# A change to a kernel

A Trainium2 kernel in raw Bass. Each change is traced through the code before it is run; then its result is given, and at the end why.

## The kernel

This version passes the check below.

~~~python
from contextlib import ExitStack
import concourse.bass as bass
from concourse import mybir
ALU = mybir.AluOpType
ACT = mybir.ActivationFunctionType
AX_X = mybir.AxisListType.X
F32 = mybir.dt.float32
F32R = mybir.dt.float32r
P = 128
BLOCK = 512
LN_EPS = 1e-5
LR = 0.01
WD = 0.01
MAX_ALR = 0.1
ADAM_EPS = 1e-8
def widths(D, E, HF):
    packs = []
    for names in ((("Wk", D), ("Wv", D), ("W1", D), ("Wlr", D), ("blr", 1), ("vectors", 7 + E * HF // D)),
                  (("W2", D), ("W2T", D), ("Wq", D), ("rW", E), ("rb", E), ("b2", D))):
        pack, first = {}, 0
        for name, width in names:
            pack[name] = (first, width)
            first += width
        packs.append((pack, first))
    return packs
def memory_and_experts(nc, x, early, late, fW1, fW2, out):
    B, S, D = x.shape
    E, H, HF = fW1.shape
    N = B * S
    T = N // P
    NB = N // BLOCK
    TB = BLOCK // P
    C = HF // P
    assert D == P and H == P and T == NB * TB
    UB = E * C
    STEPS = NB * E
    PIECES = 4
    GRAD_SCALE = 2.0 * MAX_ALR / D
    x_v = x.rearrange("b s d -> (b s) d").rearrange("(p t) d -> p t d", p=P)
    out_v = out.rearrange("b s d -> (b s) d").rearrange("(p t) d -> p t d", p=P)
    with ExitStack() as ctx:
        def sb(name, shape, dt=F32):
            return ctx.enter_context(nc.sbuf_tensor(name, shape, dt))
        def sem(name):
            return ctx.enter_context(nc.semaphore(name))
        bank = [ctx.enter_context(nc.psum_tensor(f"bank{i}", [P, BLOCK], F32)) for i in range(8)]
        x_tok = sb("x_tok", [P, T, D])
        xn_tok = sb("xn_tok", [P, T, D])
        x1_tok = xn_tok
        xnT = sb("xnT", [P, N])
        kT = sb("kT", [P, N])
        vT = sb("vT", [P, N])
        sig1 = sb("sig1", [P, N])
        s1 = sb("s1", [P, N])
        h1T = sb("h1T", [P, N])
        sig2 = sb("sig2", [P, N])
        s2 = sb("s2", [P, N])
        alrT = sb("alrT", [P, N])
        qT = sb("qT", [P, N])
        k_tok = sb("k_tok", [P, T, D])
        h1_tok = sb("h1_tok", [P, T, D])
        dz2_tok = kT[:].rearrange("p (t d) -> p t d", d=D)
        dz1_tok = h1T[:].rearrange("p (t d) -> p t d", d=D)
        hvT, dh1T = vT, vT
        dpT = alrT
        u2T, dz2T = sig2, sig2
        d2T = sig2
        u1T, dz1T = sig1, sig1
        d1T = s1
        r_sig1, r_h1T, r_sig2, rT = s1, xnT, s2, vT
        zT = alrT
        zt_tok = h1_tok
        z_hi = sb("z_hi", [P, N], F32R)
        z_lo = sb("z_lo", [P, N], F32R)
        fW_raw = sb("fW_raw", [P, E * HF])
        fW1_hi = sb("fW1_hi", [P, E * HF], F32R)
        fW1_lo = sb("fW1_lo", [P, E * HF], F32R)
        fW2_sb = sb("fW2_sb", [P, E * C * H])
        wT = sb("wT", [TB * E, NB * P])
        b2_diag = sb("b2_diag", [TB * E, BLOCK])
        def buffers(*tensors):
            return [tensor[:, i * BLOCK:(i + 1) * BLOCK] for tensor in tensors for i in range(NB)]
        g_buf = buffers(sig1, h1T, k_tok[:].rearrange("p t d -> p (t d)"))
        G_RING = len(g_buf)
        y_tok = xnT[:].rearrange("p (t d) -> p t d", d=D)
        ident = sb("ident", [P, P])
        (early_at, early_width), (late_at, late_width) = widths(D, E, HF)
        early_sb = sb("early_sb", [P, early_width])
        late_sb = sb("late_sb", [P, late_width])
        def part(pack, at, name):
            first, width = at[name]
            return pack[:, first:first + width]
        wk_sb, wv_sb, w1_sb, wlr_b, blr_b, cols = (part(early_sb, early_at, n) for n in early_at)
        w2_sb, w2T_sb, wq_sb, rw_sb, rb_b, _ = (part(late_sb, late_at, n) for n in late_at)
        BK, BQ, BV, B1, B2, G, BB, FB1 = range(8)
        w1n, w2n = sb("w1n", [P, P]), sb("w2n", [P, P])
        adam_tmp = sb("adam_tmp", [P, 2, P])
        gb = sb("gb", [P, 2, NB])
        gbs = sb("gbs", [P, 2])
        gb_tmp = sb("gb_tmp", [P, 2])
        bn = sb("bn", [P, 2])
        stats = sb("stats", [P, T, 6])
        LX, LR_, L1, LZ, LY = range(5)
        mv = sb("mv", [P, 5, T, 2])
        vpe = sb("vpe", [P, 5, T])
        rstd = sb("rstd", [P, 5, T])
        shift = sb("shift", [P, 2, T])
        minus_half = sb("minus_half", [P, TB])
        ramp = sb("ramp", [P, TB, E])
        lg, ex, pr, eq, oh1, oh2 = (kT[:, i * T * E:(i + 1) * T * E].rearrange("p (t e) -> p t e", e=E)
                                    for i in range(6))
        w_tok = sb("w_tok", [P, T, E])
        red = kT[:, 6 * T * E:7 * T * E].rearrange("p (i t) -> p i t", t=T)
        x_in = [sem(f"x_in{i}") for i in range(NB)]
        early_in, late_in, fw1_in, fw2_in = (sem(n) for n in ("early_in", "late_in", "fw1_in", "fw2_in"))
        out_done = sem("out_done")
        zeroed, ident_ready, half_ready, table_ready, ramp_ready = (sem(n) for n in (
            "zeroed", "ident_ready", "half_ready", "table_ready", "ramp_ready"))
        b2_zeroed, b2_in, fw_hi_done, fw_lo_done = (sem(n) for n in (
            "b2_zeroed", "b2_in", "fw_hi_done", "fw_lo_done"))
        dve_step = sem("dve_step")
        vpe_ready = [sem(f"vpe_ready{i}") for i in range(5)]
        rstd_ready = [sem(f"rstd_ready{i}") for i in range(5)]
        xn_ready, k_mm, kT_ready, v_mm, vT_ready, z1_mm, sig1_ready = (sem(n) for n in (
            "xn_ready", "k_mm", "kT_ready", "v_mm", "vT_ready", "z1_mm", "sig1_ready"))
        s1_done, h1_done, hv_done, alr_mm, alr_ready, z2_mm, sig2_ready, s2_done = (sem(n) for n in (
            "s1_done", "h1_done", "hv_done", "alr_mm", "alr_ready", "z2_mm", "sig2_ready", "s2_done"))
        e_done, u2_done, d2_done, dz2_done, dh1_mm, dh1_done, u1_done, d1_done, dz1_done = (
            sem(n) for n in ("e_done", "u2_done", "d2_done", "dz2_done", "dh1_mm", "dh1_done",
                             "u1_done", "d1_done", "dz1_done"))
        tr_mm, tr_out, q_mm, qT_ready, gw2_mm, gw1_mm, w2n_ready, w1n_ready, bn_ready = (
            sem(n) for n in ("tr_mm", "tr_out", "q_mm", "qT_ready", "gw2_mm", "gw1_mm",
                             "w2n_ready", "w1n_ready", "bn_ready"))
        rz1_mm, rsig1_ready, rh1_done, rz2_mm, rsig2_ready, r_done, r_tr = (sem(n) for n in (
            "rz1_mm", "rsig1_ready", "rh1_done", "rz2_mm", "rsig2_ready", "r_done", "r_tr"))
        x1_ready, zt_ready, zt_tr, zT_ready, zhi_done, zlo_done = (
            sem(n) for n in ("x1_ready", "zt_ready", "zt_tr",
                             "zT_ready", "zhi_done", "zlo_done"))
        lg_mm, lg_shift, ex_ready, w_ready, w_tr, wT_ready = (sem(n) for n in (
            "lg_mm", "lg_shift", "ex_ready", "w_ready", "w_tr", "wT_ready"))
        rs1_done, rs2_done, shift_ready, lg_read, dp_done = (sem(n) for n in (
            "rs1_done", "rs2_done", "shift_ready", "lg_read", "dp_done"))
        h_mm, g_done, y_mm, b2_mm, init_done, acc_done, yn_done = (sem(n) for n in (
            "h_mm", "g_done", "y_mm", "b2_mm", "init_done", "acc_done", "yn_done"))
        WAVE = ["v", "dh1", "dz2", "qa", "z2", "k", "z1", "gw2", "h1", "alr", "dz1", "kp", "qb", "x", "gw1"]
        LAG = {"dh1": -1, "dz2": -1, "z2": 0, "v": 1, "k": 0, "gw2": -1, "z1": 1, "h1": 0,
               "alr": 1, "dz1": -1, "kp": 2, "x": 3, "gw1": -1}
        def wave(w):
            for what in WAVE:
                b = w + LAG.get(what, 0)
                if what == "qa" and w == NB:
                    yield "q", 1
                elif what == "qb" and w >= NB - 1:
                    yield "q", 0 if w < NB else 2
                elif what[0] != "q" and 0 <= b < NB:
                    yield what, b
        TURNS = [("x", 0), ("x", 1), ("x", 2)]
        for w in range(NB + 1):
            TURNS += [step for step in wave(w) if step[0] in ("x", "k", "h1", "dz2", "dz1")]
        PARTS = [(TB * b, TB) for b in range(NB - 1)] + [(T - TB, TB // 2), (T - TB // 2, TB // 2)]
        def part_tiles(q):
            return slice(PARTS[q][0], sum(PARTS[q]))
        def turn(kind, b):
            return TURNS.index((kind, b))
        WARM_UP = 28
        H_BANK, Y_BANK, B2_BANK = (0, 1, 5), (6, 2), 3
        AHEAD = 2
        NORM_R, RESIDUAL, NORM_Z, Y_STATS, Y_NORM, Z_LOW, LOGITS_SHIFT, ROUTE = -2, -1, 0, 1, 2, 2, 4, (5, 6)
        R_TR, Z_TR, LOGITS, EXP, W_TR, B2_TERM = -2, 2, 3, 5, 7, 8
        def due(position, slot):
            b, rest = divmod(slot - position, E)
            return b + 1 if rest == 0 and 0 <= b < NB - 1 else None
        RZ1, RZ2 = (0, 1, 2, 0), (3, 5, 6, 2)
        def tiles(b):
            return range(TB * b, TB * b + TB)
        def cut(tensor, b):
            return tensor[:, b * BLOCK:(b + 1) * BLOCK]
        def tok(tensor, b):
            return tensor[:, TB * b:TB * b + TB, :]
        def col(i):
            return cols[:, i:i + 1]
        def bank3(i):
            return bank[i][:].rearrange("p (t d) -> p t d", d=P)
        block = ctx.enter_context(nc.Block())
        @block.sync
        def _(sp):
            def load_x(b):
                sp.dma_start(tok(x_tok, b), tok(x_v, b)).then_inc(x_in[b], 16)
            load_x(0)
            sp.dma_start(early_sb[:], early).then_inc(early_in, 16)
            load_x(1)
            load_x(2)
            sp.dma_start(late_sb[:], late).then_inc(late_in, 16)
            load_x(3)
            sp.dma_start(fW_raw[:].rearrange("p (e f) -> p e f", f=HF),
                         fW1.rearrange("e h f -> h e f")).then_inc(fw1_in, 16)
            sp.dma_start(fW2_sb[:].rearrange("p (e h) -> p e h", h=H),
                         fW2.rearrange("e (c f) h -> f (e c) h", f=P)).then_inc(fw2_in, 16)
            b2_first, b2_width = late_at["b2"]
            sp.wait_ge(b2_zeroed, 1)
            for t in range(TB):
                sp.dma_start(b2_diag[t * E:(t + 1) * E, t * H:(t + 1) * H],
                             late[0:E, b2_first:b2_first + b2_width]).then_inc(b2_in, 16)
            for q in range(len(PARTS)):
                sp.wait_ge(yn_done, q + 1)
                sp.dma_start(out_v[:, part_tiles(q), :], x1_tok[:, part_tiles(q), :]).then_inc(out_done, 16)
            sp.wait_ge(out_done, 16 * len(PARTS))
        @block.gpsimd
        def _(pool):
            pool.memset(ident[:], 0.0).then_inc(zeroed, 1)
            pool.wait_ge(zeroed, 1)
            pool.affine_select(out=ident[:], in_=ident[:], compare_op=ALU.not_equal, fill=1.0, base=0,
                               pattern=[[-1, P]], channel_multiplier=1).then_inc(ident_ready, 1)
            pool.memset(minus_half[:], -0.5).then_inc(half_ready, 1)
            pool.wait_ge(half_ready, 1)
            def rsqrt(ln, b, where=None):
                where = where or slice(TB * b, TB * b + TB)
                pool.wait_ge(vpe_ready[ln], b + 1)
                pool.tensor_tensor(rstd[:, ln, where], vpe[:, ln, where],
                                   minus_half[:, 0:where.stop - where.start],
                                   ALU.pow).then_inc(rstd_ready[ln], 1)
            rsqrt(LX, 0)
            rsqrt(LX, 1)
            rsqrt(LX, 2)
            rsqrt(LX, 3)
            pool.iota(ramp[:], pattern=[[0, TB], [-1, E]], base=E, channel_multiplier=0,
                      allow_small_or_imprecise_dtypes=True).then_inc(ramp_ready, 1)
            pool.memset(b2_diag[:], 0.0).then_inc(b2_zeroed, 1)
            def split_weights(piece):
                if piece == 0:
                    pool.wait_ge(fw1_in, 16)
                s = slice(piece * E * HF // PIECES, (piece + 1) * E * HF // PIECES)
                pool.tensor_scalar(fW1_hi[:, s], fW_raw[:, s], 1.0, 0.0, ALU.mult, ALU.add).then_inc(fw_hi_done, 1)
                pool.wait_ge(fw_hi_done, piece + 1)
                pool.tensor_tensor(fW1_lo[:, s], fW_raw[:, s], fW1_hi[:, s].bitcast(F32),
                                   ALU.subtract).then_inc(fw_lo_done, 1)
            split_weights(0)
            for w in range(NB):
                pool.wait_ge(h1_done, w + 1)
                pool.wait_ge(vT_ready, w + 1)
                pool.tensor_tensor(cut(hvT, w), cut(h1T, w), cut(vT, w), ALU.subtract).then_inc(hv_done, 1)
                if w + 1 < PIECES:
                    split_weights(w + 1)
                pool.wait_ge(u2_done, w + 1)
                pool.tensor_tensor(cut(d2T, w), cut(s2, w), cut(u2T, w), ALU.subtract).then_inc(d2_done, 1)
                pool.wait_ge(u1_done, w + 1)
                pool.tensor_tensor(cut(d1T, w), cut(s1, w), cut(u1T, w), ALU.subtract).then_inc(d1_done, 1)
            rsqrt(LR_, 0)
            rsqrt(LZ, 0)
            rsqrt(L1, 0)
            for slot in range(-AHEAD, STEPS):
                b = due(NORM_R, slot)
                if b:
                    rsqrt(LR_, b)
                b = due(RESIDUAL, slot)
                if b:
                    rsqrt(LZ, b)
                    rsqrt(L1, b)
                b = due(Y_STATS, slot - E)
                if b:
                    rsqrt(LY, b - 1)
            for q in (NB - 1, NB):
                rsqrt(LY, q, part_tiles(q))
        @block.tensor
        def _(pe):
            def mm(out_, lhsT, rhs, start=True, stop=True):
                return pe.matmul(out_, lhsT, rhs, start=start, stop=stop)
            def transposed(kind, b, pieces):
                n = turn(kind, b)
                if n:
                    pe.wait_ge(tr_out, n)
                for i in range(TB):
                    last = pe.transpose(bank[7][:, i * P:(i + 1) * P], pieces(i), ident[:])
                last.then_inc(tr_mm, 1)
            def feature_major_x(b):
                pe.wait_ge(xn_ready, b + 1)
                transposed("x", b, lambda i: xn_tok[:, TB * b + i, :])
            def token_major(kind, source, b, ready):
                pe.wait_ge(ready, b + 1)
                transposed(kind, b, lambda i: source[:, b * BLOCK + i * P:b * BLOCK + (i + 1) * P])
            def k_product(b):
                pe.wait_ge(tr_out, turn("x", b) + 1)
                if b:
                    pe.wait_ge(kT_ready, b)
                mm(bank[1][:], wk_sb, cut(xnT, b)).then_inc(k_mm, 1)
            def q_product(b):
                pe.wait_ge(late_in, 16)
                if b:
                    pe.wait_ge(qT_ready, b)
                else:
                    pe.wait_ge(kT_ready, NB)
                mm(bank[1][:], wq_sb, cut(xnT, b)).then_inc(q_mm, 1)
            def v_product(b):
                if b:
                    pe.wait_ge(alr_ready, b)
                mm(bank[2][:], wv_sb, cut(xnT, b)).then_inc(v_mm, 1)
            def alr_product(b):
                pe.wait_ge(vT_ready, b + 1)
                mm(bank[2][:], wlr_b, cut(xnT, b)).then_inc(alr_mm, 1)
            def z1_product(b):
                pe.wait_ge(kT_ready, b + 1)
                if b:
                    pe.wait_ge(sig1_ready, b)
                    pe.wait_ge(s1_done, b)
                mm(bank[3][:], w1_sb, cut(kT, b)).then_inc(z1_mm, 1)
            def z2_product(b):
                pe.wait_ge(h1_done, b + 1)
                if b == 0:
                    pe.wait_ge(late_in, 16)
                else:
                    pe.wait_ge(sig2_ready, b)
                    pe.wait_ge(s2_done, b)
                mm(bank[5][:], w2_sb, cut(h1T, b)).then_inc(z2_mm, 1)
            def dh1_product(b):
                pe.wait_ge(dz2_done, b + 1)
                if b:
                    pe.wait_ge(dh1_done, b)
                mm(bank[6][:], w2T_sb, cut(dz2T, b)).then_inc(dh1_mm, 1)
            def gradient(into, left, right, b, kind, done):
                pe.wait_ge(tr_out, turn(kind, b) + 1)
                for t in tiles(b):
                    last = mm(into, left[:, t, :], right[:, t, :], start=(t == 0), stop=(t == T - 1))
                if b == NB - 1:
                    last.then_inc(done, 1)
            def keep_clock(scratch, count):
                for _ in range(count):
                    pe.transpose(bank[scratch][:, 0:P], ident[:], ident[:])
            pe.wait_ge(ident_ready, 1)
            keep_clock(6, WARM_UP)
            feature_major_x(0)
            pe.wait_ge(early_in, 16)
            k_product(0)
            feature_major_x(1)
            v_product(0)
            z1_product(0)
            k_product(1)
            alr_product(0)
            feature_major_x(2)
            steps = {
                "dh1": dh1_product, "z2": z2_product, "v": v_product, "z1": z1_product,
                "alr": alr_product, "kp": k_product, "q": q_product, "x": feature_major_x,
                "k": lambda b: token_major("k", kT, b, kT_ready),
                "h1": lambda b: token_major("h1", h1T, b, h1_done),
                "dz2": lambda b: token_major("dz2", dz2T, b, dz2_done),
                "dz1": lambda b: token_major("dz1", dz1T, b, dz1_done),
                "gw2": lambda b: gradient(bank[0][:, 0:P], h1_tok, dz2_tok, b, "dz2", gw2_mm),
                "gw1": lambda b: gradient(bank[4][:, 0:P], k_tok, dz1_tok, b, "dz1", gw1_mm),
            }
            for w in range(NB + 1):
                for what, b in wave(w):
                    steps[what](b)
            q_product(NB - 1)
            def rz1_product(b):
                if b == 0:
                    pe.wait_ge(w1n_ready, 1)
                pe.wait_ge(qT_ready, NB)
                if b == NB - 1:
                    pe.wait_ge(rs1_done, 1)
                mm(bank[RZ1[b]][:], w1n[:], cut(qT, b)).then_inc(rz1_mm, 1)
            def rz2_product(b):
                pe.wait_ge(rh1_done, b + 1)
                if b == 0:
                    pe.wait_ge(w2n_ready, 1)
                    pe.wait_ge(dh1_done, NB)
                if b == NB - 1:
                    pe.wait_ge(rs1_done, 3)
                mm(bank[RZ2[b]][:], w2n[:], cut(r_h1T, b)).then_inc(rz2_mm, 1)
            def r_transpose(b):
                pe.wait_ge(r_done, b + 1)
                if b:
                    pe.wait_ge(lg_read, b)
                for i in range(TB):
                    last = pe.transpose(bank[4][:, i * P:(i + 1) * P],
                                        rT[:, b * BLOCK + i * P:b * BLOCK + (i + 1) * P], ident[:])
                last.then_inc(r_tr, 1)
            def z_transpose(b):
                pe.wait_ge(zt_ready, b + 1)
                if b:
                    pe.wait_ge(zhi_done, b)
                    pe.wait_ge(wT_ready, b)
                else:
                    pe.wait_ge(dh1_done, NB)
                for i, t in enumerate(tiles(b)):
                    last = pe.transpose(bank[7][:, i * P:(i + 1) * P], zt_tok[:, t, :], ident[:])
                last.then_inc(zt_tr, 1)
            def logits(b):
                pe.wait_ge(zT_ready, b + 1)
                pe.wait_ge(x1_ready, b + 1)
                for i, t in enumerate(tiles(b)):
                    last = mm(bank[4][:, i * E:(i + 1) * E], zT[:, t * P:(t + 1) * P], rw_sb)
                last.then_inc(lg_mm, 1)
            def w_transpose(b):
                pe.wait_ge(w_ready, b + 1)
                pe.wait_ge(zhi_done, b + 1)
                pe.transpose(bank[7][0:TB * E, 0:P], w_tok[:, TB * b:TB * b + TB, :].rearrange("p t e -> p (t e)"),
                             ident[:]).then_inc(w_tr, 1)
            def b2_term(b):
                if b == 0:
                    pe.wait_ge(b2_in, 16 * TB)
                    pe.wait_ge(rs2_done, 1)
                else:
                    pe.wait_ge(init_done, b)
                pe.wait_ge(wT_ready, b + 1)
                mm(bank[B2_BANK][:], wT[:, b * P:(b + 1) * P], b2_diag[:]).then_inc(b2_mm, 1)
            keep_clock(7, 6)
            rz1_product(0)
            keep_clock(7, 8)
            rz1_product(1)
            rz2_product(0)
            rz1_product(2)
            r_transpose(0)
            rz1_product(3)
            keep_clock(7, 48)
            rz2_product(1)
            rz2_product(2)
            z_transpose(0)
            keep_clock(3, 3)
            rz2_product(3)
            logits(0)
            def product3(into, w_hi, w_lo, a_hi, a_lo, start, stop):
                mm(into, w_hi, a_hi, start=start, stop=False)
                mm(into, w_lo, a_hi, start=False, stop=False)
                return mm(into, w_hi, a_lo, start=False, stop=stop)
            def hidden(n):
                j, i = divmod(n, UB)
                s = slice(i * P, (i + 1) * P)
                if i == 0:
                    pe.wait_ge(zhi_done, j + 1)
                    pe.wait_ge(zlo_done, j + 1)
                if n >= len(H_BANK):
                    pe.wait_ge(g_done, n - len(H_BANK) + 1)
                product3(bank[H_BANK[n % len(H_BANK)]][:], fW1_hi[:, s], fW1_lo[:, s], cut(z_hi, j), cut(z_lo, j),
                         True, True).then_inc(h_mm, 1)
            def output(m):
                e = m % E
                into = bank[Y_BANK[m % len(Y_BANK)]]
                pe.wait_ge(g_done, C * m + C)
                if m >= len(Y_BANK):
                    pe.wait_ge(acc_done, m - len(Y_BANK) + 1)
                for i in range(TB):
                    for c in range(C):
                        last = mm(into[:, i * P:(i + 1) * P], g_buf[(C * m + c) % G_RING][:, i * P:(i + 1) * P],
                                  fW2_sb[:, (e * C + c) * H:(e * C + c + 1) * H], start=(c == 0), stop=(c == C - 1))
                last.then_inc(y_mm, 1)
            pe.wait_ge(fw_lo_done, PIECES)
            pe.wait_ge(rs1_done, NB)
            pe.wait_ge(rs2_done, 2)
            for slot in range(-AHEAD, STEPS):
                if slot + AHEAD < STEPS:
                    for c in range(C):
                        hidden(C * (slot + AHEAD) + c)
                if slot == 0:
                    w_transpose(0)
                    pe.wait_ge(fw2_in, 16)
                    pe.wait_ge(rs2_done, NB)
                if slot == 1:
                    b2_term(0)
                if due(B2_TERM, slot):
                    b2_term(due(B2_TERM, slot))
                if slot >= 0:
                    output(slot)
                if due(R_TR, slot):
                    r_transpose(due(R_TR, slot))
                if due(Z_TR, slot):
                    z_transpose(due(Z_TR, slot))
                if due(LOGITS, slot):
                    logits(due(LOGITS, slot))
                if due(W_TR, slot):
                    w_transpose(due(W_TR, slot))
        @block.scalar
        def _(act):
            def copy(dst, src, s, **kw):
                act.activation(dst, src, ACT.Identity, **kw).then_inc(s, 1)
            def sigmoid(b, product, source, into, bias, s):
                act.wait_ge(product, b + 1)
                act.activation(cut(into, b), source[:], ACT.Sigmoid, bias=bias).then_inc(s, 1)
            def transposed(kind, b, into):
                n = turn(kind, b)
                act.wait_ge(tr_mm, n + 1)
                act.activation(into, bank3(7), ACT.Identity).then_inc(tr_out, 1)
            def xnT_out(b):
                transposed("x", b, cut(xnT, b).rearrange("p (t d) -> p t d", d=P))
            def kT_out(b):
                act.wait_ge(k_mm, b + 1)
                copy(cut(kT, b), bank[1][:], kT_ready, bias=col(BK))
            def sig1_out(b):
                sigmoid(b, z1_mm, bank[3], sig1, col(B1), sig1_ready)
            def vT_out(b):
                act.wait_ge(v_mm, b + 1)
                copy(cut(vT, b), bank[2][:], vT_ready, bias=col(BV))
            def qT_out(b):
                act.wait_ge(q_mm, b + 1)
                copy(cut(qT, b), bank[1][:], qT_ready, bias=col(BQ))
            def alr_out(b):
                sigmoid(b, alr_mm, bank[2], alrT, blr_b, alr_ready)
            act.wait_ge(half_ready, 1)
            act.activation(gb_tmp[:, 0:1], minus_half[:, 0:1], ACT.Sigmoid).then_inc(table_ready, 1)
            xnT_out(0)
            act.wait_ge(early_in, 16)
            kT_out(0)
            xnT_out(1)
            vT_out(0)
            sig1_out(0)
            kT_out(1)
            alr_out(0)
            xnT_out(2)
            steps = {
                "z2": lambda b: sigmoid(b, z2_mm, bank[5], sig2, col(B2), sig2_ready),
                "v": vT_out, "z1": sig1_out, "alr": alr_out, "kp": kT_out, "q": qT_out, "x": xnT_out,
                "k": lambda b: transposed("k", b, tok(k_tok, b)),
                "h1": lambda b: transposed("h1", b, tok(h1_tok, b)),
                "dz2": lambda b: transposed("dz2", b, tok(dz2_tok, b)),
                "dz1": lambda b: transposed("dz1", b, tok(dz1_tok, b)),
            }
            for w in range(NB + 1):
                for what, b in wave(w):
                    if what in steps:
                        steps[what](b)
            qT_out(NB - 1)
            def rsig1_out(b):
                if b == 0:
                    act.wait_ge(bn_ready, 1)
                    act.wait_ge(dz1_done, NB)
                sigmoid(b, rz1_mm, bank[RZ1[b]], r_sig1, bn[:, 0:1], rsig1_ready)
            def rsig2_out(b):
                sigmoid(b, rz2_mm, bank[RZ2[b]], r_sig2, bn[:, 1:2], rsig2_ready)
            def zT_out(b):
                act.wait_ge(zt_tr, b + 1)
                copy(cut(zT, b), bank[7][:], zT_ready, scale=col(G), bias=col(BB))
                copy(cut(z_hi, b), bank[7][:], zhi_done, scale=col(G), bias=col(BB))
            def exponentials(b):
                act.wait_ge(lg_shift, b + 1)
                act.activation(tok(ex, b), tok(lg, b), ACT.Exp).then_inc(ex_ready, 1)
            def wT_out(b):
                act.wait_ge(w_tr, b + 1)
                copy(wT[:, b * P:(b + 1) * P], bank[7][0:TB * E, 0:P], wT_ready)
            rsig1_out(0)
            rsig1_out(1)
            rsig2_out(0)
            rsig1_out(2)
            rsig1_out(3)
            rsig2_out(1)
            rsig2_out(2)
            zT_out(0)
            rsig2_out(3)
            exponentials(0)
            def gelu(n):
                act.wait_ge(h_mm, n + 1)
                if n >= G_RING:
                    act.wait_ge(y_mm, (n - G_RING) // C + 1)
                act.activation(g_buf[n % G_RING], bank[H_BANK[n % len(H_BANK)]][:], ACT.Gelu,
                               bias=col(FB1 + n % UB)).then_inc(g_done, 1)
            for slot in range(-AHEAD, STEPS):
                if slot + AHEAD < STEPS:
                    for c in range(C):
                        gelu(C * (slot + AHEAD) + c)
                if slot == 0:
                    wT_out(0)
                if due(Z_TR, slot):
                    zT_out(due(Z_TR, slot))
                if due(EXP, slot):
                    exponentials(due(EXP, slot))
                if due(W_TR, slot):
                    wT_out(due(W_TR, slot))
        @block.vector
        def _(dve):
            steps = [0]
            def step(ins):
                ins.then_inc(dve_step, 1)
                steps[0] += 1
                return steps[0]
            def link(ins):
                count = step(ins)
                yield
                dve.wait_ge(dve_step, count)
            def run(*pieces):
                pieces = list(pieces)
                while pieces:
                    pieces = [p for p in pieces if next(p, "end") != "end"]
            def advance(pieces, count):
                for _ in range(count):
                    next(pieces, None)
            def span(b):
                return slice(TB * b, TB * b + TB)
            def statistics(ln, where, source):
                for i, t in enumerate(where):
                    last = dve.bn_stats(stats[:, t, :], source(i, t))
                yield from link(last)
                for t in where:
                    last = dve.bn_aggr(mv[:, ln, t, :], stats[:, t, :])
                yield from link(last)
            def plus_eps(ln, where):
                dve.tensor_scalar(vpe[:, ln, where], mv[:, ln, where, 1], LN_EPS, None,
                                  ALU.add).then_inc(vpe_ready[ln], 1)
            def normalise(ln, b, into, source, scale):
                for t in tiles(b):
                    last = dve.tensor_scalar(into[:, t, :], source[:, t, :], mv[:, ln, t, 0:1],
                                             scale[:, t:t + 1], ALU.subtract, ALU.mult)
                return last
            def x_stats(b):
                dve.wait_ge(x_in[b], 16)
                run(statistics(LX, tiles(b), lambda i, t: x_tok[:, t, :]))
                plus_eps(LX, span(b))
            def x_norm(b):
                dve.wait_ge(rstd_ready[LX], b + 1)
                normalise(LX, b, xn_tok, x_tok, rstd[:, LX, :]).then_inc(xn_ready, 1)
            def layer1(b):
                dve.wait_ge(sig1_ready, b + 1)
                dve.scalar_tensor_tensor(out=cut(s1, b), in0=bank[3][:], scalar=col(B1),
                                         in1=cut(sig1, b), op0=ALU.add, op1=ALU.mult).then_inc(s1_done, 1)
                dve.wait_ge(s1_done, b + 1)
                dve.tensor_tensor(cut(h1T, b), cut(s1, b), cut(kT, b), ALU.add).then_inc(h1_done, 1)
            def layer1_slope(b):
                dve.scalar_tensor_tensor(out=cut(u1T, b), in0=cut(s1, b), scalar=1.0, in1=cut(sig1, b),
                                         op0=ALU.subtract, op1=ALU.mult).then_inc(u1_done, 1)
            def layer2(b):
                dve.wait_ge(sig2_ready, b + 1)
                dve.scalar_tensor_tensor(out=cut(s2, b), in0=bank[5][:], scalar=col(B2),
                                         in1=cut(sig2, b), op0=ALU.add, op1=ALU.mult).then_inc(s2_done, 1)
                dve.wait_ge(s2_done, b + 1)
                dve.scalar_tensor_tensor(out=cut(u2T, b), in0=cut(s2, b), scalar=1.0, in1=cut(sig2, b),
                                         op0=ALU.subtract, op1=ALU.mult).then_inc(u2_done, 1)
                dve.wait_ge(hv_done, b + 1)
                dve.tensor_tensor(cut(hvT, b), cut(s2, b), cut(hvT, b), ALU.add).then_inc(e_done, 1)
                dve.wait_ge(e_done, b + 1)
                dve.wait_ge(alr_ready, b + 1)
                dve.scalar_tensor_tensor(out=cut(dpT, b), in0=cut(hvT, b), scalar=GRAD_SCALE,
                                         in1=cut(alrT, b), op0=ALU.mult, op1=ALU.mult).then_inc(dp_done, 1)
                dve.wait_ge(dp_done, b + 1)
                dve.wait_ge(d2_done, b + 1)
                dve.scalar_tensor_tensor(out=cut(dz2T, b), in0=cut(dpT, b), scalar=1.0, in1=cut(d2T, b),
                                         op0=ALU.mult, op1=ALU.mult,
                                         accum_out=gb[:, 1, b:b + 1]).then_inc(dz2_done, 1)
            def layer1_back(b):
                dve.wait_ge(dh1_mm, b + 1)
                dve.tensor_tensor(cut(dh1T, b), bank[6][:], cut(dpT, b), ALU.add).then_inc(dh1_done, 1)
                dve.wait_ge(dh1_done, b + 1)
                dve.wait_ge(d1_done, b + 1)
                dve.scalar_tensor_tensor(out=cut(dz1T, b), in0=cut(dh1T, b), scalar=1.0, in1=cut(d1T, b),
                                         op0=ALU.mult, op1=ALU.mult,
                                         accum_out=gb[:, 0, b:b + 1]).then_inc(dz1_done, 1)
            def adam(new, old, g, tmp, rcp, ready):
                yield from link(dve.tensor_scalar(tmp, g, -1.0, ADAM_EPS, ALU.mult, ALU.add))
                yield from link(dve.scalar_tensor_tensor(out=tmp, in0=g, scalar=ADAM_EPS, in1=tmp, op0=ALU.add,
                                              op1=ALU.max))
                yield from link(dve.reciprocal(rcp, tmp))
                yield from link(dve.scalar_tensor_tensor(out=tmp, in0=g, scalar=-LR, in1=rcp, op0=ALU.mult, op1=ALU.mult))
                last = dve.scalar_tensor_tensor(out=new, in0=old, scalar=1.0 - LR * WD, in1=tmp,
                                                op0=ALU.mult, op1=ALU.add)
                last.then_inc(ready, 1)
            x_stats(0)
            x_stats(1)
            x_norm(0)
            x_stats(2)
            x_norm(1)
            x_stats(3)
            x_norm(2)
            dve.wait_ge(early_in, 16)
            x_norm(3)
            for w in range(NB + 1):
                if w < NB:
                    layer1(w)
                if w:
                    layer1_back(w - 1)
                if w < NB:
                    layer1_slope(w)
                    layer2(w)
            dve.wait_ge(late_in, 16)
            dve.wait_ge(gw2_mm, 1)
            run(adam(w2n[:], w2_sb, bank[0][:, 0:P], adam_tmp[:, 0, :], adam_tmp[:, 1, :], w2n_ready))
            dve.wait_ge(dz1_done, NB)
            run(link(dve.tensor_reduce(gbs[:], gb[:], AX_X, ALU.add)))
            dve.wait_ge(w2n_ready, 1)
            dve.wait_ge(gw1_mm, 1)
            run(adam(w1n[:], w1_sb, bank[4][:, 0:P], adam_tmp[:, 0, :], adam_tmp[:, 1, :], w1n_ready),
                adam(bn[:], cols[:, B1:B1 + 2], gbs[:], gb_tmp[:], gb[:, 0, 0:2], bn_ready))
            dve.wait_ge(bn_ready, 1)
            def retrieve1(b):
                dve.wait_ge(rsig1_ready, b + 1)
                dve.scalar_tensor_tensor(out=cut(r_sig1, b), in0=bank[RZ1[b]][:], scalar=bn[:, 0:1],
                                         in1=cut(r_sig1, b), op0=ALU.add, op1=ALU.mult).then_inc(rs1_done, 1)
                dve.wait_ge(rs1_done, b + 1)
                dve.wait_ge(qT_ready, b + 1)
                dve.tensor_tensor(cut(r_h1T, b), cut(r_sig1, b), cut(qT, b), ALU.add).then_inc(rh1_done, 1)
            def retrieve2(b):
                dve.wait_ge(rsig2_ready, b + 1)
                dve.scalar_tensor_tensor(out=cut(r_sig2, b), in0=bank[RZ2[b]][:], scalar=bn[:, 1:2],
                                         in1=cut(r_sig2, b), op0=ALU.add, op1=ALU.mult).then_inc(rs2_done, 1)
                dve.wait_ge(rs2_done, b + 1)
                dve.tensor_tensor(cut(rT, b), cut(r_sig2, b), cut(r_h1T, b), ALU.add).then_inc(r_done, 1)
            def norm_r(b):
                dve.wait_ge(r_tr, b + 1)
                yield from statistics(LR_, tiles(b), lambda i, t: bank[4][:, i * P:(i + 1) * P])
                plus_eps(LR_, span(b))
            def residual(b):
                dve.wait_ge(rstd_ready[LR_], b + 1)
                for i, t in enumerate(tiles(b)):
                    last = dve.scalar_tensor_tensor(out=x1_tok[:, t, :], in0=bank[4][:, i * P:(i + 1) * P],
                                                    scalar=rstd[:, LR_, t:t + 1], in1=x_tok[:, t, :],
                                                    op0=ALU.mult, op1=ALU.add)
                last.then_inc(x1_ready, 1)
                dve.tensor_tensor(shift[:, 0, span(b)], mv[:, LR_, span(b), 0], rstd[:, LR_, span(b)],
                                  ALU.mult).then_inc(shift_ready, 1)
                yield
                dve.wait_ge(x1_ready, b + 1)
                yield from statistics(L1, tiles(b), lambda i, t: x1_tok[:, t, :])
                dve.tensor_scalar(vpe[:, LZ, span(b)], mv[:, L1, span(b), 1], 1.0 + LN_EPS, LN_EPS * LN_EPS,
                                  ALU.mult, ALU.add).then_inc(vpe_ready[LZ], 1)
                plus_eps(L1, span(b))
            def norm_z(b):
                dve.wait_ge(rstd_ready[LZ], b + 1)
                normalise(L1, b, zt_tok, x1_tok, rstd[:, LZ, :]).then_inc(zt_ready, 1)
            def z_low(b):
                dve.wait_ge(zhi_done, b + 1)
                dve.tensor_tensor(cut(z_lo, b), cut(zT, b), cut(z_hi, b).bitcast(F32),
                                  ALU.subtract).then_inc(zlo_done, 1)
            def wide(v):
                return v.unsqueeze(2).to_broadcast([P, TB, E])
            def small(i, b):
                return red[:, i, span(b)]
            MX, SM, RS, M1, F1, M2, F2, DN = range(8)
            def shift_logits(b):
                if b == 0:
                    dve.wait_ge(ramp_ready, 1)
                dve.wait_ge(lg_mm, b + 1)
                dve.tensor_tensor(tok(lg, b), bank[4][:, 0:TB * E].rearrange("p (t e) -> p t e", e=E),
                                  rb_b.unsqueeze(1).to_broadcast([P, TB, E]), ALU.add).then_inc(lg_read, 1)
                yield
                dve.wait_ge(lg_read, b + 1)
                yield from link(dve.tensor_reduce(small(MX, b), tok(lg, b), AX_X, ALU.max))
                dve.tensor_tensor(tok(lg, b), tok(lg, b), wide(small(MX, b)),
                                  ALU.subtract).then_inc(lg_shift, 1)
            def route(b):
                e, p, q, first, second = (tok(v, b) for v in (ex, pr, eq, oh1, oh2))
                total, inverse, top, rank, top2, denom = (small(v, b) for v in (SM, RS, M1, F1, M2, DN))
                done = {}
                def chain(ins):
                    done["chain"] = step(ins)
                def side(make, *operands, **kw):
                    if "side" in done:
                        dve.wait_ge(dve_step, done["side"])
                    done["side"] = step(make(*operands, **kw))
                def chained():
                    yield
                    dve.wait_ge(dve_step, done["chain"])
                dve.wait_ge(ex_ready, b + 1)
                chain(dve.tensor_reduce(top, e, AX_X, ALU.max))
                side(dve.tensor_reduce, total, e, AX_X, ALU.add)
                yield from chained()
                chain(dve.tensor_tensor(q, e, wide(top), ALU.is_equal))
                side(dve.reciprocal, inverse, total)
                yield from chained()
                chain(dve.tensor_tensor(q, q, ramp[:], ALU.mult))
                side(dve.tensor_tensor, p, e, wide(inverse), ALU.mult)
                yield from chained()
                chain(dve.tensor_reduce(rank, q, AX_X, ALU.max))
                yield from chained()
                chain(dve.tensor_tensor(first, q, wide(rank), ALU.is_equal))
                yield from chained()
                chain(dve.scalar_tensor_tensor(out=e, in0=first, scalar=-2.0, in1=e, op0=ALU.mult,
                                               op1=ALU.add))
                yield from chained()
                chain(dve.tensor_reduce(top2, e, AX_X, ALU.max))
                yield from chained()
                chain(dve.tensor_tensor(q, e, wide(top2), ALU.is_equal))
                side(dve.tensor_tensor, denom, top, top2, ALU.add)
                yield from chained()
                chain(dve.tensor_tensor(q, q, ramp[:], ALU.mult))
                side(dve.tensor_tensor, denom, denom, inverse, ALU.mult)
                yield from chained()
                chain(dve.tensor_reduce(rank, q, AX_X, ALU.max))
                side(dve.tensor_scalar, denom, denom, 1e-8, None, ALU.max)
                yield from chained()
                chain(dve.tensor_tensor(second, q, wide(rank), ALU.is_equal))
                side(dve.reciprocal, denom, denom)
                yield from chained()
                chain(dve.tensor_tensor(first, first, second, ALU.add))
                side(dve.tensor_tensor, p, p, wide(denom), ALU.mult)
                yield
                dve.wait_ge(dve_step, done["side"])
                dve.tensor_tensor(tok(w_tok, b), p, first, ALU.mult).then_inc(w_ready, 1)
            def start_sum(j):
                dve.wait_ge(b2_mm, j + 1)
                dve.wait_ge(rstd_ready[L1], j + 1)
                for i, t in enumerate(tiles(j)):
                    last = dve.scalar_tensor_tensor(out=y_tok[:, t, :], in0=x1_tok[:, t, :],
                                                    scalar=rstd[:, L1, t:t + 1],
                                                    in1=bank[B2_BANK][:, i * P:(i + 1) * P],
                                                    op0=ALU.mult, op1=ALU.add)
                last.then_inc(init_done, 1)
            def add_expert(m):
                j, e = divmod(m, E)
                dve.wait_ge(y_mm, m + 1)
                if e:
                    dve.wait_ge(acc_done, m)
                else:
                    dve.wait_ge(w_ready, j + 1)
                    dve.wait_ge(init_done, j + 1)
                for i, t in enumerate(tiles(j)):
                    last = dve.scalar_tensor_tensor(out=y_tok[:, t, :],
                                                    in0=bank[Y_BANK[m % len(Y_BANK)]][:, i * P:(i + 1) * P],
                                                    scalar=w_tok[:, t, e:e + 1], in1=y_tok[:, t, :],
                                                    op0=ALU.mult, op1=ALU.add)
                last.then_inc(acc_done, 1)
            def y_stats(q):
                first, count = PARTS[q]
                dve.wait_ge(acc_done, (first // TB + 1) * E)
                yield from statistics(LY, range(first, first + count), lambda i, t: y_tok[:, t, :])
                plus_eps(LY, part_tiles(q))
            def y_norm(q):
                where = part_tiles(q)
                dve.wait_ge(rstd_ready[LY], q + 1)
                dve.wait_ge(shift_ready, where.start // TB + 1)
                yield from link(dve.scalar_tensor_tensor(out=shift[:, 1, where], in0=mv[:, LY, where, 0],
                                                         scalar=-1.0, in1=rstd[:, LY, where],
                                                         op0=ALU.mult, op1=ALU.mult))
                yield from link(dve.tensor_tensor(shift[:, 1, where], shift[:, 1, where],
                                                  shift[:, 0, where], ALU.subtract))
                for t in range(where.start, where.stop):
                    last = dve.tensor_scalar(y_tok[:, t, :], y_tok[:, t, :], rstd[:, LY, t:t + 1],
                                             shift[:, 1, t:t + 1], ALU.mult, ALU.add)
                yield from link(last)
                dve.tensor_tensor(x1_tok[:, where, :], x1_tok[:, where, :], y_tok[:, where, :],
                                  ALU.add).then_inc(yn_done, 1)
            retrieve1(0)
            retrieve1(1)
            retrieve2(0)
            run(norm_r(0))
            retrieve1(2)
            run(residual(0))
            retrieve1(3)
            norm_z(0)
            retrieve2(1)
            retrieve2(2)
            run(shift_logits(0))
            z_low(0)
            run(route(0))
            retrieve2(3)
            for slot in range(-AHEAD, STEPS):
                if slot >= 0:
                    if slot % E == 0:
                        start_sum(slot // E)
                    add_expert(slot)
                if due(NORM_R, slot):
                    run(norm_r(due(NORM_R, slot)))
                if due(RESIDUAL, slot):
                    run(residual(due(RESIDUAL, slot)))
                if due(NORM_Z, slot):
                    norm_z(due(NORM_Z, slot))
                if due(Y_STATS, slot - E):
                    run(y_stats(due(Y_STATS, slot - E) - 1))
                if due(Z_LOW, slot):
                    z_low(due(Z_LOW, slot))
                if due(Y_NORM, slot - E):
                    run(y_norm(due(Y_NORM, slot - E) - 1))
                if due(LOGITS_SHIFT, slot):
                    run(shift_logits(due(LOGITS_SHIFT, slot)))
                if due(ROUTE[0], slot):
                    routing = route(due(ROUTE[0], slot))
                    advance(routing, 7)
                if due(ROUTE[1], slot):
                    run(routing)
            run(y_stats(NB - 1), y_stats(NB))
            run(y_norm(NB - 1), y_norm(NB))
_OUTS = [((8, 256, 128), 'float32')]
def kernel(**inputs):
    import numpy as _np
    import concourse.bacc as _bacc
    from concourse import mybir as _mybir
    from concourse.bass_utils import run_bass_kernel_spmd as _run
    a = {name[3:]: _np.asarray(value) for name, value in inputs.items()}
    E, D, HF = a["ffn_W1"].shape
    vectors = [a[f"attn_{n}"] for n in ("bk", "bq", "bv", "b1", "b2")] + [a["ffn_ln_g"], a["ffn_ln_b"]]
    parts = {
        "Wk": a["attn_Wk"], "Wv": a["attn_Wv"], "W1": a["attn_W1"],
        "Wlr": _np.broadcast_to(a["attn_Wlr"], (D, D)), "blr": _np.broadcast_to(a["attn_blr"], (D, 1)),
        "vectors": _np.stack(vectors + list(a["ffn_b1"].reshape(-1, D)), axis=1),
        "W2": a["attn_W2"], "W2T": a["attn_W2"].T, "Wq": a["attn_Wq"], "rW": a["ffn_rW"],
        "rb": _np.broadcast_to(a["ffn_rb"], (D, E)),
        "b2": _np.concatenate([a["ffn_b2"], a["ffn_b2"], _np.zeros((32 - 2 * E, D), a["ffn_b2"].dtype),
                               a["ffn_b2"], _np.zeros((D - 32 - E, D), a["ffn_b2"].dtype)]),
    }
    early, late = (_np.concatenate([parts[n] for n in at], axis=1) for at, _ in widths(D, E, HF))
    nc = _bacc.Bacc("TRN2", target_bir_lowering=False, num_devices=1)
    arrays, args = {}, []
    for name, value in (("x", a["attn_x"]), ("early", early), ("late", late), ("fW1", a["ffn_W1"]),
                        ("fW2", a["ffn_W2"])):
        value = _np.ascontiguousarray(value)
        arrays[f"in_{name}_dram"] = value
        args.append(nc.dram_tensor(f"in_{name}_dram", value.shape, _mybir.dt.from_np(value.dtype),
                                   kind="ExternalInput").ap())
    for i, (shape, dtype) in enumerate(_OUTS):
        dt = _mybir.dt.from_np(_np.dtype(dtype))
        args.append(nc.dram_tensor(f"out_{i}_dram", shape, dt, kind="ExternalOutput").ap())
    memory_and_experts(nc, *args)
    r = _run(nc, [arrays], core_ids=[0])
    return r.results[0]["out_0_dram"]
~~~

## The check

Each version is built for the chip and then run in the instruction-level simulator with its race detector on. The run must end, and the outputs must be finite and agree with the reference within bounds. A version can fail by a data race, a semaphore race, a deadlock, NaN or inf, wrong values, a read of memory that it has not written, or a refusal by the build. The simulator fills memory that was never written with NaN and refuses most reads of bytes that still belong to an earlier tile.

## Change 1, to the kernel above

~~~diff
--- before.py
+++ after.py
@@ -76,8 +76,11 @@
         fW1_hi = sb("fW1_hi", [P, E * HF], F32R)
         fW1_lo = sb("fW1_lo", [P, E * HF], F32R)
         fW2_sb = sb("fW2_sb", [P, E * C * H])
-        wT = sb("wT", [TB * E, NB * P])
-        b2_diag = sb("b2_diag", [TB * E, BLOCK])
+        TE = TB * E
+        w_parts = sb("w_parts", [P, NB, 4 * TE], F32R)
+        wT = sb("wT", [P, NB * P], F32R)
+        b2_raw = sb("b2_raw", [P, BLOCK])
+        b2_diag = sb("b2_diag", [P, BLOCK], F32R)
         def buffers(*tensors):
             return [tensor[:, i * BLOCK:(i + 1) * BLOCK] for tensor in tensors for i in range(NB)]
         g_buf = buffers(sig1, h1T, k_tok[:].rearrange("p t d -> p (t d)"))
@@ -116,8 +119,8 @@
         out_done = sem("out_done")
         zeroed, ident_ready, half_ready, table_ready, ramp_ready = (sem(n) for n in (
             "zeroed", "ident_ready", "half_ready", "table_ready", "ramp_ready"))
-        b2_zeroed, b2_in, fw_hi_done, fw_lo_done = (sem(n) for n in (
-            "b2_zeroed", "b2_in", "fw_hi_done", "fw_lo_done"))
+        b2_zeroed, b2_in, b2_high, b2_ready, fw_hi_done, fw_lo_done = (sem(n) for n in (
+            "b2_zeroed", "b2_in", "b2_high", "b2_ready", "fw_hi_done", "fw_lo_done"))
         dve_step = sem("dve_step")
         vpe_ready = [sem(f"vpe_ready{i}") for i in range(5)]
         rstd_ready = [sem(f"rstd_ready{i}") for i in range(5)]
@@ -136,8 +139,8 @@
         x1_ready, zt_ready, zt_tr, zT_ready, zhi_done, zlo_done = (
             sem(n) for n in ("x1_ready", "zt_ready", "zt_tr",
                              "zT_ready", "zhi_done", "zlo_done"))
-        lg_mm, lg_shift, ex_ready, w_ready, w_tr, wT_ready = (sem(n) for n in (
-            "lg_mm", "lg_shift", "ex_ready", "w_ready", "w_tr", "wT_ready"))
+        lg_mm, lg_shift, ex_ready, w_ready, w_high, w_low, w_tr, wT_ready = (sem(n) for n in (
+            "lg_mm", "lg_shift", "ex_ready", "w_ready", "w_high", "w_low", "w_tr", "wT_ready"))
         rs1_done, rs2_done, shift_ready, lg_read, dp_done = (sem(n) for n in (
             "rs1_done", "rs2_done", "shift_ready", "lg_read", "dp_done"))
         h_mm, g_done, y_mm, b2_mm, init_done, acc_done, yn_done = (sem(n) for n in (
@@ -198,8 +201,9 @@
                          fW2.rearrange("e (c f) h -> f (e c) h", f=P)).then_inc(fw2_in, 16)
             b2_first, b2_width = late_at["b2"]
             sp.wait_ge(b2_zeroed, 1)
-            for t in range(TB):
-                sp.dma_start(b2_diag[t * E:(t + 1) * E, t * H:(t + 1) * H],
+            for first in range(0, P, E):
+                t = first // E % TB
+                sp.dma_start(b2_raw[first:first + E, t * H:(t + 1) * H],
                              late[0:E, b2_first:b2_first + b2_width]).then_inc(b2_in, 16)
             for q in range(len(PARTS)):
                 sp.wait_ge(yn_done, q + 1)
@@ -225,7 +229,7 @@
             rsqrt(LX, 3)
             pool.iota(ramp[:], pattern=[[0, TB], [-1, E]], base=E, channel_multiplier=0,
                       allow_small_or_imprecise_dtypes=True).then_inc(ramp_ready, 1)
-            pool.memset(b2_diag[:], 0.0).then_inc(b2_zeroed, 1)
+            pool.memset(b2_raw[:], 0.0).then_inc(b2_zeroed, 1)
             def split_weights(piece):
                 if piece == 0:
                     pool.wait_ge(fw1_in, 16)
@@ -248,6 +252,14 @@
             rsqrt(LR_, 0)
             rsqrt(LZ, 0)
             rsqrt(L1, 0)
+            pool.wait_ge(b2_in, 16 * P // E)
+            pool.tensor_scalar(b2_diag[:], b2_raw[:], 1.0, 0.0, ALU.mult, ALU.add).then_inc(b2_high, 1)
+            pool.wait_ge(b2_high, 1)
+            for i, first in enumerate((TE, 3 * TE)):
+                rows = slice(first, first + TE)
+                pool.tensor_tensor(b2_diag[rows, :], b2_raw[rows, :], b2_diag[rows, :].bitcast(F32),
+                                   ALU.subtract).then_inc(b2_ready, 1)
+                pool.wait_ge(b2_ready, i + 1)
             for slot in range(-AHEAD, STEPS):
                 b = due(NORM_R, slot)
                 if b:
@@ -390,13 +402,12 @@
                     last = mm(bank[4][:, i * E:(i + 1) * E], zT[:, t * P:(t + 1) * P], rw_sb)
                 last.then_inc(lg_mm, 1)
             def w_transpose(b):
-                pe.wait_ge(w_ready, b + 1)
+                pe.wait_ge(w_low, b + 1)
                 pe.wait_ge(zhi_done, b + 1)
-                pe.transpose(bank[7][0:TB * E, 0:P], w_tok[:, TB * b:TB * b + TB, :].rearrange("p t e -> p (t e)"),
-                             ident[:]).then_inc(w_tr, 1)
+                pe.transpose(bank[7][:, 0:P], w_parts[:, b, :].bitcast(F32), ident[:]).then_inc(w_tr, 1)
             def b2_term(b):
                 if b == 0:
-                    pe.wait_ge(b2_in, 16 * TB)
+                    pe.wait_ge(b2_ready, 2)
                     pe.wait_ge(rs2_done, 1)
                 else:
                     pe.wait_ge(init_done, b)
@@ -533,7 +544,7 @@
                 act.activation(tok(ex, b), tok(lg, b), ACT.Exp).then_inc(ex_ready, 1)
             def wT_out(b):
                 act.wait_ge(w_tr, b + 1)
-                copy(wT[:, b * P:(b + 1) * P], bank[7][0:TB * E, 0:P], wT_ready)
+                copy(wT[:, b * P:(b + 1) * P], bank[7][:, 0:P], wT_ready)
             rsig1_out(0)
             rsig1_out(1)
             rsig2_out(0)
@@ -779,6 +790,15 @@
                 yield
                 dve.wait_ge(dve_step, done["side"])
                 dve.tensor_tensor(tok(w_tok, b), p, first, ALU.mult).then_inc(w_ready, 1)
+                yield
+                dve.wait_ge(w_ready, b + 1)
+                weight = tok(w_tok, b).rearrange("p t e -> p (t e)").unsqueeze(1).to_broadcast([P, 2, TE])
+                parts = w_parts[:, b, :].rearrange("p (i c) -> p i c", c=TE)
+                dve.tensor_scalar(parts[:, 0:2, :], weight, 1.0, None, ALU.mult).then_inc(w_high, 1)
+                yield
+                dve.wait_ge(w_high, b + 1)
+                dve.tensor_tensor(parts[:, 2:4, :], weight, parts[:, 0:2, :].bitcast(F32),
+                                  ALU.subtract).then_inc(w_low, 1)
             def start_sum(j):
                 dve.wait_ge(b2_mm, j + 1)
                 dve.wait_ge(rstd_ready[L1], j + 1)
~~~

### Trace

1. The diff, hunk by hunk.
 - Allocation: `wT` and `b2_diag` grow from `TB * E` to 128 partitions and become F32R. New: `w_parts [P, NB, 4*TE]` F32R and `b2_raw [P, BLOCK]`.
 - Semaphores: `b2_high`, `b2_ready`, `w_high`, `w_low`.
 - SP: b2 DMAs go into `b2_raw`, `P/E` of them.
 - Pool: memset of `b2_raw`; later a hi/lo split into `b2_diag`.
 - PE: `w_transpose` reads `w_parts` and writes `bank[7][:, 0:P]`; `b2_term` waits on `b2_ready`.
 - ACT: `wT_out` copies 128 partitions.
 - DVE: `route` gains two pieces.

2. Sizes. The output is (8, 256, 128), so N=2048, T=16, NB=4, TB=4. E is not printed. `b2_term(due(8, slot))` runs at slot bE+8, and DVE's `start_sum(b+1)` at slot (b+1)E needs it before `acc_done` advances. E=4 would put it a full block late, and `output` two slots on would wait for ever. The new transpose also needs 4·TE = 128 columns to match `wT`'s partitions, so TE=32 and E=8. The host's b2 rows, 8+8+16+8+88 = 128, agree.

3. b2 loads. `first` runs 0, 8, ..., 120; t = first//8 % 4. First trip: rows 0:8, columns 0:128. Fifth trip: rows 32:40, t=0. Last trip: rows 120:128, t=3, columns 384:512. That is four copies of the 32-row diagonal. There are 16 DMAs of 16, total 256; Pool waits for `16 * P // E` = 256, the full total, so no partial count can satisfy it. The memset comes before through `b2_zeroed`.

4. Is the split correct? `b2_diag[:]` takes rounded b2 on every row. Pool waits for `b2_high`, then rows 32:64 and 96:128 become raw minus hi, in place and elementwise. The groups are hi, lo, hi, lo. `parts[:, 0:2]` gives weight hi, hi and `parts[:, 2:4]` gives lo, lo. The product is w_hi·b_hi + w_hi·b_lo + w_lo·b_hi + w_lo·b_lo, the full product. Values agree.

5. Does Pool's new wait close a cycle? SP issues the b2 DMAs after loads and `b2_zeroed`, and Pool does that memset before the loop over w. SP's output waits come after these DMAs. Nothing in the DMAs depends on Pool's later work, so it is only a delay. `b2_ready` reaches 1, then 2; PE's `wait_ge(b2_ready, 2)` covers both subtractions, and Pool itself had waited for `b2_high` before them.

6. Route. After `w_tok` is written with `w_ready`, the generator yields, waits for `w_ready` b+1, writes the hi parts, waits for `w_high` b+1, and writes the lo parts with `w_low`. Same-engine read-after-write is covered, which the Trainium skill's Vector engine page requires. For b=0 `run` drains it all; for b=1..3 `advance(routing, 7)` takes seven pieces at slot 8(b-1)+5 and `run(routing)` takes the rest at +6, before `w_transpose` at +7. Each block has its own `w_parts[:, b, :]`, so nothing is overwritten.

7. Bank 7. Could the wider transpose collide with ACT's reads? `w_transpose` keeps `wait_ge(zhi_done, b + 1)`, ACT's last read of that bank; the next `z_transpose` waits for `wT_ready`. The widened output has the same waits on all four quadrants. The transpose is [128,128] F32 by `ident`, and ACT writes all rows of `wT` as F32R, so both matmul operands are F32R. Bank 3 keeps `rs2_done` and `init_done`. Gpsimd touches SBUF only.

8. Space: HF is needed. It is not printed, but the ring fixes it well. `G_RING` is 12, `AHEAD` is 2, and with C=4 the ring holds exactly (2+1)·4 = 12 buffers; small tables `lg` to `oh2` and `red` are squeezed into `kT`, a sign of scarcity. So HF = 512 is the likely value.

9. Bytes per partition before the change, with HF=512.
 - Sixteen tensors of 2048 fp32 (`x_tok`, `xn_tok`, `xnT`, `kT`, `vT`, `sig1`, `s1`, `h1T`, `sig2`, `s2`, `alrT`, `qT`, `k_tok`, `h1_tok`, `z_hi`, `z_lo`): 16·8192 = 131072.
 - `fW_raw`, `fW1_hi`, `fW1_lo`, `fW2_sb`: 4·16384 = 65536; sum 196608.
 - `wT` 2048, `b2_diag` 2048; `ident` 512: 201216.
 - `early_sb`: (512+1+7+32)·4 = 2208; `late_sb`: (384+16+128)·4 = 2112: 205536.
 - `w1n`, `w2n` 1024; `adam_tmp` 1024: 207584.
 - `gb` 32, `gbs`, `gb_tmp`, `bn` 24: 207640.
 - `stats` 384, `mv` 640, `vpe` 320, `rstd` 320, `shift` 128: 209432.
 - `minus_half` 16, `ramp` 128, `w_tok` 512: 210088.

10. The limit. The Trainium skill's SBUF page gives 224 KiB active less 16 KiB of descriptor scratch, about 208 KiB = 212992 bytes. The old kernel leaves about 2,800. Widening `wT` and `b2_diag` to 128 partitions costs nothing, as bytes are reserved on all partitions. `w_parts` adds 4·128·4 = 2048 and `b2_raw` adds 512·4 = 2048. New sum: 214184, which is about 1,300 over. Either new tensor alone would fit; both do not. All are entered on one `ExitStack`, so none is released before the end.

11. Could HF be 256? Then the four weight tensors halve and `early_sb` loses 64 bytes, leaving over 30 KiB spare, and the change would fit. The exact ring size and the packing into `kT` speak against that, though they do not prove it.

12. Weighing. Synchronisation, values and operand rules all close. The riskiest new access otherwise is PE's read of `w_parts`, closed by `pe.wait_ge(w_low, b + 1)`. The one fault is space: about 209.2 KiB wanted against 208, met at allocation, before anything runs and on every schedule. The forecast is a refusal by the build; what remains open is the unprinted HF and the exact limit.

Verdict before the run: the build refuses it (chance of passing: 18 in 100).

### Result

The version passed the check. It also gave the right result on a Trainium2 chip.

## Why change 1 passed

A near version failed with a data race:

~~~text
RaceCondition: Serialization hazard (Pool instruction with Q7 core 0 reading SBUF partitions 32-47 then Pool instruction with Q7 core 2 reading SBUF partitions 32-47): the earlier instruction is Pool instruction #39 and engine Pool is only synchronized with Pool instructions through #38 when the current instruction issues; two Q7 cores both reading, or both writing, the same 16 SBUF partitions at the same time can corrupt data and hang the Pool engine (seen on trn2 hardware). Make the Pool engine wait for the earlier instruction's completion before it issues the current one.
Earlier instruction:
[cut]
~~~

From that version to this one:

~~~diff
--- before.py
+++ after.py
@@ -256,8 +256,9 @@
             pool.tensor_scalar(b2_diag[:], b2_raw[:], 1.0, 0.0, ALU.mult, ALU.add).then_inc(b2_high, 1)
             pool.wait_ge(b2_high, 1)
-            for first in (TE, 3 * TE):
+            for i, first in enumerate((TE, 3 * TE)):
                 rows = slice(first, first + TE)
                 pool.tensor_tensor(b2_diag[rows, :], b2_raw[rows, :], b2_diag[rows, :].bitcast(F32),
                                    ALU.subtract).then_inc(b2_ready, 1)
+                pool.wait_ge(b2_ready, i + 1)
             for slot in range(-AHEAD, STEPS):
                 b = due(NORM_R, slot)
~~~

The place that could most easily have broken is the Pool engine's split of `b2_diag`. By the settled rule, Q7 cores are counted from the operand's start partition. The full-width `pool.tensor_scalar(b2_diag[:], ...)` therefore has core 2 on partitions 32-47, while the subtraction on rows 32:64 has core 0 there. `pool.wait_ge(b2_high, 1)` separates those two.

After the loop, cores are counted from 0 again. `due(NORM_R, slot)` already gives 1 at slot -2, so `rsqrt(LR_, 1)` is the next Pool instruction. Its wait on `vpe_ready` says nothing about the subtractions, and `start_sum(0)`, which depends on `b2_ready` through `b2_mm`, comes later on the Vector queue.

The near version lacks `pool.wait_ge(b2_ready, i + 1)`. Its message names core 0 and then core 2, both reading 32-47, with instruction #39 unsynchronized. #39 is the subtraction on rows 32:64, the only Pool instruction that puts core 0 on partitions 32-47; the later one is cut from the message, and the next full-width Pool instruction is that `rsqrt`. The second slice, rows 96:128, has only 32 rows and needs two cores, so it has no core 2. The added waits reach 1 and 2, so both subtractions finish first. The message states the rule that decides the case.

The trace in hindsight. Step 8 went wrong: "So HF = 512 is the likely value." HF is not printed. A ring of 12 buffers also works with C=2, and packing tables into `kT` proves nothing about size. Step 9's sum recounts correctly for 512, and step 10's 214184 bytes exceeds 212992, but the refusal rested on that guess. The pass shows that HF is smaller than 512 or that the allocator's limit is above 212992 bytes; at HF=256 the sum is 181352 bytes. Step 11 saw this alternative and still ranked it second.

Step 2 also counts the host's b2 rows as agreeing with E=8. They total D for any E that leaves the zero blocks non-negative, so they are no evidence. `w_parts` filling 128 transposed rows is what gives E=8.

Step 5 stopped at `b2_ready` reaching 2 for PE. It never asked which Q7 core handles rows 32:64 against the full-width instructions on either side, so the real risk was not examined. The waits on `b2_high` and `b2_ready` in the sixth hunk are printed and close it.

To carry over. When a change adds Pool instructions whose operands start at a partition other than 0, count the Q7 cores from each start, and check that a wait on completion or an explicit drain stands before and after them wherever an earlier or later Pool instruction puts another core on the same 16 partitions, both reading or both writing. Do not rest a space refusal on a shape that is not printed.
